# A change to a kernel

A Trainium2 kernel in Tile for eight cores. Each change is traced through the code before it is run; then its result is given, and at the end why.

## The inputs

From the reference program:

~~~python
kernel_name = 'mk_seq_preln_d1_jaxref_r4_bbb792'
~~~

The reference program's inputs, by name, type and shape, before any split over the cores:

~~~text
L0_attn_x: bfloat16 [1, 2048, 512]
L0_attn_ln1_g: bfloat16 [512]
L0_attn_ln1_b: bfloat16 [512]
L0_attn_ln2_g: bfloat16 [512]
L0_attn_ln2_b: bfloat16 [512]
L0_attn_tm_decay: bfloat16 [512]
L0_attn_tm_first: bfloat16 [512]
L0_attn_tm_mk: bfloat16 [1, 1, 512]
L0_attn_tm_mv: bfloat16 [1, 1, 512]
L0_attn_tm_mr: bfloat16 [1, 1, 512]
L0_attn_Wk: bfloat16 [512, 512]
L0_attn_Wv: bfloat16 [512, 512]
L0_attn_Wr: bfloat16 [512, 512]
L0_attn_Wo: bfloat16 [512, 512]
L0_attn_cm_mk: bfloat16 [1, 1, 512]
L0_attn_cm_mr: bfloat16 [1, 1, 512]
L0_attn_Wkey: bfloat16 [2048, 512]
L0_attn_Wval: bfloat16 [512, 2048]
L0_attn_Wcr: bfloat16 [512, 512]
L0_ffn_w_gate_up: bfloat16 [4096, 512]
L0_ffn_w_down: bfloat16 [512, 2048]
~~~

## The kernel

This version passes the check below.

~~~python
import numpy as np
import concourse.bass as bass
from concourse import mybir
from concourse.libnrt import PhysicalAddress, get_dma_mask_from_physical, logical_to_physical_core_id
from concourse.masks import make_identity
DT = mybir.dt.bfloat16
F32 = mybir.dt.float32
ALU = mybir.AluOpType
ACTF = mybir.ActivationFunctionType
EPS = 1e-5
G8 = [list(range(8))]
def input_shard_spec():
    return {}
def core_rank_and_root(arm):
    rank = arm.logical % 8
    root = logical_to_physical_core_id(arm.logical - rank, arm.node_id_4, trn_type="TRN2")
    return rank, PhysicalAddress.from_phys(root), get_dma_mask_from_physical(arm.pa.phys, root)
def kernel(tc, ins, outs):
    nc = tc.nc
    x = ins["L0_attn_x"]
    out = outs[0]
    with (
        tc.sbuf_pool(name="const", bufs=1) as cp,
        tc.sbuf_pool(name="wts", bufs=1) as wp,
        tc.sbuf_pool(name="acts", bufs=1) as ap,
        tc.sbuf_pool(name="work", bufs=2) as kp,
        tc.psum_pool(name="ps", bufs=7) as pp,
        tc.psum_pool(name="psm", bufs=1) as pm,
    ):
        ident = cp.tile([128, 128], DT, name="ident")
        make_identity(nc, ident[:])
        def psum(name, shape=(128, 512), dt=F32):
            return pp.tile(list(shape), dt, name=name, tag="ps")
        mask_d = nc.inline_tensor(
            np.concatenate([np.zeros((1, 128)), np.ones((7, 128))]).astype(np.float32), name="mask_c"
        )
        c8 = np.zeros((8, 28), np.float32)
        for k in range(4):
            c8[0:4, k] = c8[4:8, 4 + k] = 1.0 / 512
            c8[k, 8 + 2 * k : 10 + 2 * k] = 1, 0
            c8[4 + k, 8 + 2 * k : 10 + 2 * k] = 0, 1
            c8[k, 16 + 2 * k : 18 + 2 * k] = -1, 0
            c8[4 + k, 16 + 2 * k : 18 + 2 * k] = 1, -1
            c8[4 + k, 24 + k] = 1
        c8_d = nc.inline_tensor(c8, name="c8_c")
        misc = pm.tile([128, 512], F32, name="misc")
        xh = ap.tile([8, 128], DT, name="xh")
        xt = [ap.tile([128, 512], DT, name=f"x{h}") for h in range(2)]
        names = [["ln1_g", "ln1_b", "tm_mr", "tm_mv"], ["ln2_g", "ln2_b", "cm_mk", "cm_mr"]]
        prm = [[cp.tile([128, 128], DT, name=f"prm{s}{i}") for i in range(4)] for s in range(2)]
        for s, i in ((0, 0), (0, 1), (0, 2), (0, 3), (1, 0), (1, 1), (1, 2), (1, 3)):
            nc.vector.memset(prm[s][i][:], 0.0)
        def load_param(eng, s, i):
            v = ins["L0_attn_" + names[s][i]]
            v = v[:] if len(v.shape) == 1 else v[0, 0, :]
            eng.dma_start(out=prm[s][i][0:4, :], in_=v.rearrange("(c p) -> c p", p=128))
        def wt(name, src, rows, cols):
            t = wp.tile([128, cols // 128, rows], DT, name=name)
            nc.sync.dma_start_transpose(out=t[:], in_=src)
            return t
        wr = [wt("wr0", ins["L0_attn_Wr"][0:256, :], 256, 512)]
        nc.scalar.preload_act_table_set("silu_and_others")
        h8 = cp.tile([8, 28], F32, name="h8")
        nc.gpsimd.dma_start(out=h8[:], in_=c8_d[:, :])
        load_param(nc.sync, 0, 0)
        load_param(nc.sync, 0, 2)
        load_param(nc.gpsimd, 0, 3)
        load_param(nc.gpsimd, 0, 1)
        pid = nc.scalar.partition_id()
        nc.scalar.dma_start(out=xt[0][:], in_=x[0, bass.ds(pid * 256, 128), :])
        nc.scalar.dma_start(
            out=xh[:], in_=x[0, bass.ds(((pid + 7) & 7) * 256 + 254, 2), :].rearrange("r (k p) -> (r k) p", k=4)
        )
        nc.scalar.dma_start(out=xt[1][:], in_=x[0, bass.ds(pid * 256 + 128, 128), :])
        load_param(nc.scalar, 1, 0)
        mask = cp.tile([128, 1], F32, name="mask")
        nc.gpsimd.dma_start(
            out=mask[:], in_=mask_d[bass.ds(nc.gpsimd.partition_id(), 1), :].rearrange("a p -> p a")
        )
        nhalf = cp.tile([128, 1], F32, name="nhalf")
        nc.vector.memset(nhalf[:], -0.5)
        avg = cp.tile([128, 128], F32, name="avg")
        nc.vector.memset(avg[:], 1.0 / 512)
        def warm_up(n):
            for i in range(n):
                nc.tensor.matmul(misc[:, 0:128], ident[:], ident[:], start=True, stop=True)
        wr.append(wt("wr1", ins["L0_attn_Wr"][256:512, :], 256, 512))
        wv = wt("wv", ins["L0_attn_Wv"][:, :], 512, 512)
        wo = wt("wo", ins["L0_attn_Wo"][:, :], 512, 512)
        wkey = [wt(f"wkey{j}", ins["L0_attn_Wkey"][1024 * j : 1024 * j + 1024, :], 1024, 512) for j in range(2)]
        wcr = wt("wcr", ins["L0_attn_Wcr"][:, :], 512, 512)
        wval = [wt(f"wval{j}", ins["L0_attn_Wval"][:, 1024 * j : 1024 * j + 1024], 512, 1024) for j in range(2)]
        wg, wu = [], []
        for j in range(2):
            wg.append(wt(f"wg{j}", ins["L0_ffn_w_gate_up"][1024 * j : 1024 * j + 1024, :], 1024, 512))
            wu.append(wt(f"wu{j}", ins["L0_ffn_w_gate_up"][2048 + 1024 * j : 2048 + 1024 * j + 1024, :], 1024, 512))
        wd = [wt(f"wd{j}", ins["L0_ffn_w_down"][:, 1024 * j : 1024 * j + 1024], 512, 1024) for j in range(2)]
        ET = mybir.EngineType
        with tc.manual_schedule(engines={ET.PE, ET.DVE, ET.Activation, ET.Pool}):
            par, parm, mixb = [None] * 2, [None] * 2, [[None] * 2 for _ in range(2)]
            def params(s):
                pps = misc[:, 128 + 16 * s : 144 + 16 * s]
                for i in range(4):
                    c = 128 + 16 * s + 4 * i
                    nc.tensor.matmul(misc[:, c : c + 4], prm[s][i][:], ident[:, 0:4], start=True, stop=True)
                return pps
            def keep_params(s, pps):
                par[s] = cp.tile([128, 16], F32, name=f"par{s}")
                nc.scalar.copy(par[s][:], pps)
            ohm = cp.tile([128, 4, 130], DT, name="ohm")
            sel8 = cp.tile([128, 2, 4], DT, name="sel8")
            turner = cp.tile([128, 258], DT, name="turner")
            def spreads():
                nc.vector.tensor_copy(turner[:, 2:130], ident[:])
                nc.vector.memset(turner[:, 0:2], 0.0)
                nc.vector.tensor_tensor(turner[:, 130:258], ident[:], turner[:, 1:129], ALU.subtract)
            def spread(s, i, nm):
                ps = psum(nm)
                for k in range(4):
                    nc.tensor.matmul(
                        ps[:, 128 * k : 128 * k + 128],
                        ident[:, k : k + 1].to_broadcast([128, 128]),
                        prm[s][i][:],
                        start=True,
                        stop=True,
                    )
                return ps
            def keep(ps, nm):
                t = cp.tile([128, 512], DT, name=nm)
                nc.scalar.copy(t[:], ps[:])
                return t
            def mix_weights(s, i):
                mixb[s][i] = cp.tile([128, 4, 128], DT, name=f"mixb{s}{i}")
                nc.gpsimd.tensor_copy(
                    mixb[s][i][:], par[s][:, 8 + 4 * i : 12 + 4 * i].unsqueeze(2).to_broadcast([128, 4, 128])
                )
            def masked_params(s):
                parm[s] = cp.tile([128, 8], F32, name=f"parm{s}")
                nc.vector.tensor_scalar(parm[s][:], par[s][:, 0:8], mask[:], None, ALU.mult)
            def aggregate(st, n, nm):
                mv = kp.tile([128, 2], F32, name=f"mv{nm}")
                nc.vector.bn_aggr(mv[:n], st[:n].rearrange("p a b -> p (a b)"))
                return mv
            def moments(srcs, n, nm):
                st = kp.tile([128, len(srcs), 6], F32, name=f"st{nm}")
                for i, src in enumerate(srcs):
                    nc.vector.bn_stats(st[:n, i, :], src)
                return aggregate(st, n, nm)
            def stats(srcs, n, e, nm):
                return finish_stats(moments(srcs, n, nm), n, e, nm)
            def finish_stats(mv, n, e, nm):
                ve = kp.tile([128, 1], F32, name=f"ve{nm}")
                rs = kp.tile([128, 1], F32, name=f"rs{nm}")
                nc.vector.tensor_scalar(ve[:n], mv[:n, 1:2], e, None, ALU.add)
                nc.gpsimd.tensor_tensor(rs[:n], ve[:n], nhalf[:n], ALU.pow)
                return mv, rs
            def first_scale(var, n, nm, of=1.0):
                ve = kp.tile([128, 1], F32, name=f"ve{nm}")
                rs = [kp.tile([128, 1], F32, name=f"rs{nm}{i}") for i in range(2)]
                nc.vector.tensor_scalar(ve[:n], var, (1.0 + EPS) * of, EPS * EPS, ALU.mult, ALU.add)
                nc.gpsimd.tensor_tensor(rs[0][:n], ve[:n], nhalf[:n], ALU.pow)
                return rs
            def second_variance(var, n, nm, of=1.0):
                ve = kp.tile([128, 1], F32, name=f"vf{nm}")
                nc.vector.tensor_scalar(ve[:n], var, 0.25 * of, 0.25 * EPS, ALU.mult, ALU.add)
                return ve
            def neg_mean(mv, rs, n, i, nm):
                t = kp.tile([128, 1], F32, name=f"nm{nm}")
                nc.vector.scalar_tensor_tensor(t[:n], mv[:n, 0:1], -1.0, rs[i][:n], ALU.mult, ALU.mult)
                return t
            def affine(dst, src, n, nmr, rs, i):
                nc.scalar.activation(dst, src, ACTF.Identity, bias=nmr[:n], scale=rs[i][:n])
            def normed(src, n, mv, rs, nm):
                z = kp.tile([128, 512], DT, name=f"z{nm}")
                nc.vector.tensor_scalar(z[:n], src, mv[:n, 0:1], rs[:n], ALU.subtract, ALU.mult)
                return z
            def flip(z):
                zps = [psum("zp", (128, 2, 128), DT) for _ in range(2)]
                for k in range(4):
                    nc.tensor.transpose(zps[k // 2][:, k % 2, :], z[:, 128 * k : 128 * k + 128], ident[:])
                return zps
            def turn_gain(zt, c0, xg, dt, first=True):
                for k in range(4):
                    nc.tensor.matmul(
                        zt[k // 2][:, k % 2, 0 : c0 + 129],
                        xg[:, 128 * k : 128 * k + 128],
                        dt[:, 1 - c0 : 130],
                        start=first and k % 2 == 0,
                        stop=False,
                    )
            def turn_bias(zt, c0, s, rows, first=False):
                for k in range(4):
                    nc.tensor.matmul(
                        zt[k // 2][:, k % 2, 0 : c0 + 129],
                        prm[s][1][:],
                        rows(k),
                        start=first and k % 2 == 0,
                        stop=False,
                    )
            def turn_mix(zt, c0, xm, dt, last=False):
                for k in range(4):
                    nc.tensor.matmul(
                        zt[k // 2][:, k % 2, c0 : c0 + 128],
                        xm[:, 128 * k : 128 * k + 128],
                        dt[:, 130:258],
                        start=False,
                        stop=last and k % 2 == 1,
                    )
            def scaled_turner(rs, nm):
                dt = kp.tile([128, 258], DT, name=f"dt{nm}")
                nc.vector.tensor_scalar(dt[:], turner[:], rs[:], None, ALU.mult)
                return dt
            def centred(dst, src, mv, gain):
                nc.vector.scalar_tensor_tensor(dst[:], src, mv[:, 0:1], gain[:], ALU.subtract, ALU.mult)
            def two_banks(nm):
                return [psum(nm, (128, 2, 256)) for _ in range(2)]
            def put(dst, c0, zps, s, between=()):
                if s is None:
                    nc.vector.tensor_copy(dst[:, 0:2, c0 : c0 + 128], zps[0][:])
                    nc.scalar.copy(dst[:, 2:4, c0 : c0 + 128], zps[1][:])
                    return
                p = par[s]
                todo = list(between)
                for k in (0, 2, 1, 3):
                    d, zk, g, b = dst[:, k, c0 : c0 + 128], zps[k // 2][:, k % 2, :], p[:, k : k + 1], p[:, 4 + k : 5 + k]
                    if k < 2:
                        nc.vector.tensor_scalar(d, zk, g, b, ALU.mult, ALU.add)
                        if todo:
                            todo.pop(0)()
                    else:
                        nc.scalar.activation(d, zk, ACTF.Identity, bias=b, scale=g)
            def cols(t, s, j, n):
                return t[s][:, 4 * j : 4 * j + 4].unsqueeze(2).to_broadcast([128, 4, n])
            def diff(d, h, n, ks=slice(0, 4)):
                nc.vector.tensor_tensor(d[:, ks, 0:n], h[:, ks, 1 : n + 1], h[:, ks, 0:n], ALU.subtract)
            def mix(dst, h, d, mb, between=None):
                t = kp.tile([128, 4, 128], DT, name="mixt")
                nc.vector.tensor_tensor(t[:], d[:], mb[:], ALU.mult)
                if between:
                    between()
                nc.vector.tensor_tensor(dst[:], t[:], h[:, :, 0:128], ALU.add)
            hT = ap.tile([128, 4, 129], DT, name="hT")
            dT = ap.tile([128, 4, 128], DT, name="dT")
            mrA = ap.tile([128, 4, 130], DT, name="mrA")
            mvA = ap.tile([128, 4, 129], DT, name="mvA")
            mrB = ap.tile([128, 4, 128], DT, name="mrB")
            mvB = ap.tile([128, 4, 128], DT, name="mvB")
            rvT = ap.tile([128, 4, 257], DT, name="rvT")
            x0 = [ap.tile([128, 512], DT, name=f"x0_{h}") for h in range(2)]
            h2T = ap.tile([128, 4, 129], DT, name="h2T")
            d2T = ap.tile([128, 4, 128], DT, name="d2T")
            mkh = [ap.tile([128, 4, 129 - h], DT, name=f"mk{h}") for h in range(2)]
            mch = [ap.tile([128, 4, 128], DT, name=f"mc{h}") for h in range(2)]
            x2 = [ap.tile([128, 512], F32, name=f"x2_{h}") for h in range(2)]
            xx2 = [ap.tile([128, 512], F32, name=f"xx2_{h}") for h in range(2)]
            def proj(w, m, n, pss):
                for b in range(4):
                    for k in range(4):
                        nc.tensor.matmul(
                            pss[b // 2][:, b % 2, 0:n],
                            w[b // 2][:, k, 128 * (b % 2) : 128 * (b % 2) + 128]
                            if type(w) is list
                            else w[:, k, 128 * b : 128 * b + 128],
                            m[:, k, 0:n],
                            start=k == 0,
                            stop=k == 3,
                        )
                return pss
            def gate_r(rps, n, q):
                th = kp.tile([128, 2, 129], DT, name=f"th{q}")
                nc.scalar.activation(th[:, :, 0:n], rps[q][:, :, 0:n], ACTF.Tanh, scale=0.5)
                return [th]
            def gated(ths, vps, c0, n, qs=(0, 1)):
                for q in qs:
                    nc.vector.scalar_tensor_tensor(
                        rvT[:, 2 * q : 2 * q + 2, c0 : c0 + n], ths[q][:, :, 0:n], 1.0, vps[q][:, :, 0:n], ALU.add, ALU.mult
                    )
            def out_proj(h):
                c0 = 1 + 128 * h
                ops = [psum("op", (128, 256)) for _ in range(2)]
                for i in range(2):
                    f = slice(256 * i, 256 * i + 256)
                    nc.tensor.matmul(ops[i][:], ident[:], x0[h][:, f], start=True, stop=False)
                    for k in range(4):
                        nc.tensor.matmul(ops[i][:], rvT[:, k, c0 : c0 + 128], wo[:, k, f], start=False, stop=k == 3)
                return ops
            def ln2_moments(h, ops, st, i):
                nc.vector.bn_stats(st[:, i, :], ops[i][:])
                nc.scalar.copy(x2[h][:, 256 * i : 256 * i + 256], ops[i][:])
            warm_up(20)
            spreads()
            nc.vector.tensor_copy(sel8[:], ident[:, 0:4].unsqueeze(1).to_broadcast([128, 2, 4]))
            nc.vector.tensor_copy(ohm[:], ident[:, 0:4].unsqueeze(2).to_broadcast([128, 4, 130]))
            m0 = moments([xt[0][:]], 128, "a0")
            rb = [kp.tile([128, 128], DT, name=f"rb{i}") for i in range(2)]
            nc.gpsimd.tensor_tensor(rb[0][:], prm[0][1][:], prm[0][2][:], ALU.mult)
            r0 = first_scale(m0[:, 1:2], 128, "a0")
            nc.gpsimd.tensor_tensor(rb[1][:], prm[0][1][:], prm[0][3][:], ALU.mult)
            junk = kp.tile([8, 128], F32, name="junk")
            tot = kp.tile([8, 1], F32, name="tot")
            neg = kp.tile([8, 1], F32, name="neg")
            ssq = kp.tile([8, 1], F32, name="ssq")
            m8, v8 = misc[0:8, 160:161], misc[0:8, 161:162]
            nc.scalar.activation(junk[:], xh[:], ACTF.Identity, accum_out=tot[:])
            g_ps = spread(0, 0, "g_ps")
            nc.tensor.matmul(m8, h8[:, 0:8], tot[:], start=True, stop=True)
            nc.vector.tensor_scalar(neg[:], m8, -1.0, None, ALU.mult)
            ve0 = second_variance(m0[:, 1:2], 128, "a0")
            mr_ps = spread(0, 2, "mr_ps")
            nc.scalar.activation(junk[:], xh[:], ACTF.Square, bias=neg[:], accum_out=ssq[:])
            mr_bc = keep(mr_ps, "mr_bc")
            mv_ps = spread(0, 3, "mv_ps")
            p8 = psum("p8")
            for i, r in enumerate((0, 2, 3)):
                nc.tensor.matmul(
                    p8[0:8, 128 * i : 128 * i + 128],
                    sel8[:].rearrange("p h k -> p (h k)"),
                    prm[0][r][:],
                    start=True,
                    stop=True,
                )
            nc.tensor.matmul(v8, h8[:, 0:8], ssq[:], start=True, stop=True)
            xg = ap.tile([128, 512], DT, name="xg")
            xm = [ap.tile([128, 512], DT, name=f"xm{i}") for i in range(2)]
            centred(xg, xt[0][:], m0, g_ps)
            dt0 = scaled_turner(r0[0], "0")
            veh = kp.tile([8, 1], F32, name="veh")
            rh = kp.tile([8, 1], F32, name="rh")
            vh2 = kp.tile([8, 1], F32, name="vh2")
            rh2 = kp.tile([8, 1], F32, name="rh2")
            nc.vector.tensor_scalar(veh[:], v8, 1.0 + EPS, EPS * EPS, ALU.mult, ALU.add)
            a8 = kp.tile([8, 128], DT, name="a8")
            b8 = [kp.tile([8, 128], DT, name=f"b8{i}") for i in range(2)]
            cr = kp.tile([128, 4], DT, name="cr")
            inv = kp.tile([128, 1], F32, name="inv")
            nc.gpsimd.tensor_tensor(rh[:], veh[:], nhalf[:8], ALU.pow)
            nc.gpsimd.tensor_scalar(inv[:], mask[:], -1.0, 1.0, ALU.mult, ALU.add)
            nc.gpsimd.tensor_tensor(cr[:], ident[:, 0:4], inv[:].to_broadcast([128, 4]), ALU.mult)
            zr, zv = two_banks("zr"), two_banks("zv")
            turn_gain(zr, 1, xg, dt0)
            turn_gain(zv, 1, xg, dt0)
            pps0 = params(0)
            nc.vector.tensor_tensor(xm[0][:], xg[:], mr_bc[:], ALU.mult)
            nc.vector.scalar_tensor_tensor(a8[:], xh[:], neg[:], p8[0:8, 0:128], ALU.add, ALU.mult)
            nc.vector.tensor_tensor(ohm[:, :, 1], ohm[:, :, 1], mask[:].to_broadcast([128, 4]), ALU.mult)
            mv_bc = keep(mv_ps, "mv_bc")
            keep_params(0, pps0)
            de = kp.tile([8, 16], DT, name="de")
            def edges(zt, i):
                for k in range(4):
                    z = zt[k // 2][:, k % 2, :]
                    nc.tensor.matmul(z[:, 0:2], a8[:], de[:, 2 * k : 2 * k + 2], start=False, stop=False)
                    nc.tensor.matmul(z[:, 0:2], b8[i][:], de[:, 8 + 2 * k : 10 + 2 * k], start=False, stop=k % 2 == 1)
            def corrections(zt, i):
                for k in range(4):
                    nc.tensor.matmul(
                        zt[k // 2][:, k % 2, 1:2], rb[i][:], cr[:, k : k + 1], start=False, stop=False
                    )
            turn_mix(zr, 1, xm[0], dt0)
            nc.vector.tensor_tensor(b8[0][:], a8[:], p8[0:8, 128:256], ALU.mult)
            nc.vector.tensor_scalar(de[:], h8[:, 8:24], rh[:], mask[:8], ALU.mult, ALU.mult)
            for i in (2, 3, 1):
                load_param(nc.gpsimd, 1, i)
            nc.gpsimd.tensor_tensor(r0[1][:], ve0[:], nhalf[:], ALU.pow)
            mix_weights(0, 0)
            turn_bias(zr, 1, 0, lambda k: ohm[:, k, :])
            turn_bias(zv, 1, 0, lambda k: ohm[:, k, :])
            corrections(zr, 0)
            edges(zr, 0)
            corrections(zv, 1)
            nc.vector.tensor_tensor(xm[1][:], xg[:], mv_bc[:], ALU.mult)
            nc.vector.tensor_tensor(b8[1][:], a8[:], p8[0:8, 256:384], ALU.mult)
            turn_mix(zv, 1, xm[1], dt0)
            edges(zv, 1)
            nc.vector.tensor_copy(mrA[:, 0:2, :], zr[0][:, :, 0:130])
            nc.scalar.copy(mrA[:, 2:4, :], zr[1][:, :, 0:130])
            nc.vector.tensor_copy(mvA[:, 0:2, :], zv[0][:, :, 0:129])
            nc.scalar.copy(mvA[:, 2:4, :], zv[1][:, :, 0:129])
            st1 = kp.tile([128, 1, 6], F32, name="sta1")
            nc.vector.bn_stats(st1[:, 0, :], xt[1][:])
            rps0 = proj(wr, mrA, 129, two_banks("rp"))
            nm0 = neg_mean(m0, r0, 128, 1, "0")
            nc.vector.tensor_scalar(vh2[:], v8, 0.25, 0.25 * EPS, ALU.mult, ALU.add)
            nc.gpsimd.tensor_tensor(rh2[:], vh2[:], nhalf[:8], ALU.pow)
            nmh = kp.tile([8, 1], F32, name="nmh")
            m1 = aggregate(st1, 128, "a1")
            r1 = first_scale(m1[:, 1:2], 128, "a1")
            ve1 = second_variance(m1[:, 1:2], 128, "a1")
            nc.gpsimd.tensor_tensor(r1[1][:], ve1[:], nhalf[:], ALU.pow)
            nc.gpsimd.tensor_copy(hT[:, :, 0], mrA[:, :, 129])
            sel1 = cp.tile([8, 4], DT, name="sel1")
            nc.gpsimd.tensor_copy(sel1[:], h8[:, 24:28])
            mix_weights(0, 1)
            vps0 = proj(wv, mvA, 129, two_banks("vp"))
            g2_ps = spread(1, 0, "g2_ps")
            mk_ps = spread(1, 2, "mk_ps")
            pps1 = params(1)
            ths0 = gate_r(rps0, 129, 0) + gate_r(rps0, 129, 1)
            affine(x0[0][:], xt[0][:], 128, nm0, r0, 1)
            nc.vector.tensor_tensor(nmh[:], neg[:], rh2[:], ALU.mult)
            x0h = kp.tile([8, 128], DT, name="x0h")
            nc.scalar.activation(x0h[:], xh[:], ACTF.Identity, bias=nmh[:], scale=rh2[:])
            keep_params(1, pps1)
            gated(ths0, vps0, 0, 129, (0,))
            z = normed(xt[1][:], 128, m1, r1[0], "b")
            gated(ths0, vps0, 0, 129, (1,))
            zps = flip(z)
            nm1 = neg_mean(m1, r1, 128, 1, "1")
            masked_params(1)
            put(hT, 1, zps, 0)
            diff(dT, hT, 128, slice(0, 2))
            g2_bc = keep(g2_ps, "g2_bc")
            mk_bc = keep(mk_ps, "mr_bc")
            opA = out_proj(0)
            ohp = misc[:, 164:168]
            nc.tensor.matmul(ohp, x0h[:], sel1[:], start=True, stop=False)
            for b in range(4):
                for k in range(4):
                    nc.tensor.matmul(
                        misc[:, 164 + b : 165 + b],
                        wo[:, k, 128 * b : 128 * b + 128],
                        rvT[:, k, 0:1],
                        start=False,
                        stop=b == 3 and k == 3,
                    )
            rps1, zk = two_banks("rp"), two_banks("zk")
            turn_bias(zk, 0, 1, lambda k: ident[:, k : k + 1].to_broadcast([128, 129]), True)
            x2h = kp.tile([128, 4], F32, name="x2h")
            sumh = kp.tile([128, 1], F32, name="sumh")
            meanh, varh = misc[:, 168:169], misc[:, 169:170]
            dh = kp.tile([128, 4], F32, name="dh")
            sqh = kp.tile([128, 4], F32, name="sqh")
            ssh = kp.tile([128, 1], F32, name="ssh")
            stA = kp.tile([128, 2, 6], F32, name="stb0")
            om = kp.tile([128, 4], F32, name="om")
            dm = kp.tile([128, 4], F32, name="dm")
            nb = kp.tile([128, 4], F32, name="nb")
            ln2_moments(0, opA, stA, 0)
            diff(dT, hT, 128, slice(2, 4))
            nc.gpsimd.tensor_scalar(om[:], par[1][:, 8:12], -1.0, 1.0, ALU.mult, ALU.add)
            nc.gpsimd.tensor_tensor(dm[:], par[1][:, 12:16], par[1][:, 8:12], ALU.subtract)
            nc.gpsimd.tensor_tensor(nb[:], parm[1][:, 4:8], par[1][:, 4:8], ALU.subtract)
            tv = ap.tile([128, 4, 128], DT, name="tv")
            nc.gpsimd.tensor_tensor(tv[:], dT[:], mixb[0][1][:], ALU.mult)
            mix(
                mrB,
                hT,
                dT,
                mixb[0][0],
                lambda: nc.vector.tensor_scalar(x2h[:], ohp, 1.0, 0.0, ALU.mult, ALU.add, accum_out=sumh[:]),
            )
            nc.tensor.matmul(meanh, avg[:], sumh[:], start=True, stop=True)
            ln2_moments(0, opA, stA, 1)
            nc.vector.tensor_scalar(dh[:], x2h[:], meanh, None, ALU.subtract)
            mA = aggregate(stA, 128, "b0")
            nc.vector.scalar_tensor_tensor(sqh[:], dh[:], 1.0, dh[:], ALU.mult, ALU.mult, accum_out=ssh[:])
            mA, rA = finish_stats(mA, 128, 4 * EPS, "b0")
            xg2 = ap.tile([128, 512], DT, name="xg")
            proj(wr, mrB, 128, rps1)
            nc.tensor.matmul(varh, avg[:], ssh[:], start=True, stop=True)
            ths1 = gate_r(rps1, 128, 0) + gate_r(rps1, 128, 1)
            affine(x0[1][:], xt[1][:], 128, nm1, r1, 1)
            nc.vector.tensor_tensor(mvB[:], tv[:], hT[:, :, 0:128], ALU.add)
            vps1 = proj(wv, mvB, 128, two_banks("vp"))
            xm2 = ap.tile([128, 512], DT, name="xm0")
            dg = kp.tile([128, 4], F32, name="dg")
            vareh = kp.tile([128, 1], F32, name="vareh")
            rsh = kp.tile([128, 1], F32, name="rsh")
            eh = kp.tile([128, 2, 4], F32, name="eh")
            centred(xg2, x2[0][:], mA, g2_bc)
            dt2 = scaled_turner(rA, "2")
            nc.vector.tensor_scalar(vareh[:], varh, 4 * EPS, None, ALU.add)
            turn_gain(zk, 0, xg2, dt2, False)
            nc.vector.tensor_tensor(xm2[:], xg2[:], mk_bc[:], ALU.mult)
            nc.vector.tensor_tensor(dg[:], dh[:], parm[1][:, 0:4], ALU.mult)
            turn_mix(zk, 0, xm2, dt2, True)
            nc.gpsimd.tensor_tensor(rsh[:], vareh[:], nhalf[:], ALU.pow)
            nc.gpsimd.tensor_tensor(sqh[:], dg[:], rsh[:].to_broadcast([128, 4]), ALU.mult)
            nc.gpsimd.tensor_tensor(sqh[:], sqh[:], nb[:], ALU.add)
            nc.gpsimd.tensor_tensor(eh[:, 0, :], om[:], sqh[:], ALU.mult)
            nc.gpsimd.tensor_tensor(eh[:, 1, :], dm[:], sqh[:], ALU.mult)
            mix_weights(1, 0)
            mix_weights(1, 1)
            zd = two_banks("zd")
            for k in range(4):
                nc.tensor.matmul(
                    zd[k // 2][:, k % 2, 0:128],
                    xg2[:, 128 * k : 128 * k + 128],
                    dt2[:, 130:258],
                    start=k % 2 == 0,
                    stop=k % 2 == 1,
                )
            gated(ths1, vps1, 129, 128)
            opB = out_proj(1)
            for q in range(2):
                nc.scalar.copy(mkh[0][:, 2 * q : 2 * q + 2, :], zk[q][:, :, 0:129])
            nc.vector.tensor_tensor(mkh[0][:, :, 0], mkh[0][:, :, 0], eh[:, 0, :], ALU.add)
            nc.gpsimd.tensor_copy(h2T[:, :, 0], mkh[0][:, :, 128])
            stB = kp.tile([128, 2, 6], F32, name="stb1")
            for i in range(2):
                ln2_moments(1, opB, stB, i)
            mB, rB = finish_stats(aggregate(stB, 128, "b1"), 128, 4 * EPS, "b1")
            def recept_input(ks):
                for k in ks:
                    nc.vector.scalar_tensor_tensor(
                        mch[0][:, k, :],
                        zd[k // 2][:, k % 2, 0:128],
                        dm[:, k : k + 1],
                        mkh[0][:, k, 0:128],
                        ALU.mult,
                        ALU.add,
                    )
            recept_input((0, 1, 2))
            zb = normed(x2[1][:], 128, mB, rB, "b")
            recept_input((3,))
            nc.vector.tensor_tensor(mch[0][:, :, 0], mch[0][:, :, 0], eh[:, 1, :], ALU.subtract)
            kkT = ap.tile([128, 16, 256], DT, name="kkT")
            thc = [ap.tile([128, 512], F32, name=f"thc{h}") for h in range(2)]
            def key(h, j, between={}):
                for q in range(2):
                    kps = psum("kps")
                    for b4 in range(4):
                        if (q, b4) in between:
                            between[q, b4]()
                        b = 4 * q + b4
                        for k in range(4):
                            nc.tensor.matmul(
                                kps[:, 128 * b4 : 128 * b4 + 128],
                                wkey[j][:, k, 128 * b : 128 * b + 128],
                                mkh[h][:, k, 0:128],
                                start=k == 0,
                                stop=k == 3,
                            )
                    bb = 8 * j + 4 * q
                    nc.scalar.activation(
                        kkT[:, bb : bb + 4, 128 * h : 128 * h + 128], kps[:].rearrange("p (b t) -> p b t", b=4), ACTF.Silu
                    )
            def recept(h):
                cps = psum("cps")
                for k in range(4):
                    nc.tensor.matmul(cps[:], mch[h][:, k, :], wcr[:, k, :], start=k == 0, stop=k == 3)
                nc.scalar.activation(thc[h][:], cps[:], ACTF.Tanh, scale=0.5)
            y = [ap.tile([128, 512], F32, name=f"y{h}") for h in range(2)]
            z3T = ap.tile([128, 4, 256], DT, name="z3T")
            def value(h, vps, ks, between=None):
                for k in ks:
                    if k == 13 and between:
                        between()
                    nc.tensor.matmul(
                        vps[:], kkT[:, k, 128 * h : 128 * h + 128], wval[k // 8][:, k % 8, :], start=k == 0, stop=k == 15
                    )
            def ln3(h, vps):
                sk = kp.tile([128, 512], F32, name="sk")
                nc.vector.scalar_tensor_tensor(sk[:], thc[h][:], 1.0, vps[:], ALU.add, ALU.mult)
                nc.vector.scalar_tensor_tensor(y[h][:], sk[:], 0.5, xx2[h][:], ALU.mult, ALU.add)
                mv, rs = stats([y[h][:]], 128, EPS, "c%d" % h)
                return normed(y[h][:], 128, mv, rs, "c")
            key(0, 0)
            key(0, 1, {(1, 1): lambda: put(h2T, 1, flip(zb), 1)})
            diff(d2T, h2T, 128)
            mix(mkh[1], h2T, d2T, mixb[1][0])
            recept(0)
            mix(mch[1], h2T, d2T, mixb[1][1])
            for h in range(2):
                nc.vector.scalar_tensor_tensor(xx2[h][:], x2[h][:], 0.5, xt[h][:], ALU.mult, ALU.add)
            vA = psum("vps")
            value(0, vA, range(8))
            key(1, 0)
            key(1, 1)
            value(0, vA, range(8, 16))
            recept(1)
            zA = ln3(0, vA)
            vB = psum("vps")
            value(1, vB, range(16), lambda: put(z3T, 0, flip(zA), None))
            zB = ln3(1, vB)
            aT = ap.tile([128, 16, 256], DT, name="aT")
            def gated_up(h, j):
                for q in range(2):
                    gps = psum("gps")
                    ups = psum("ups")
                    for ps, w in ((gps, wg[j]), (ups, wu[j])):
                        for b4 in range(4):
                            b = 4 * q + b4
                            for k in range(4):
                                nc.tensor.matmul(
                                    ps[:, 128 * b4 : 128 * b4 + 128],
                                    w[:, k, 128 * b : 128 * b + 128],
                                    z3T[:, k, 128 * h : 128 * h + 128],
                                    start=k == 0,
                                    stop=k == 3,
                                )
                    sg = kp.tile([128, 512], DT, name="sg")
                    nc.scalar.activation(sg[:], gps[:], ACTF.Silu)
                    bb = 8 * j + 4 * q
                    nc.vector.tensor_tensor(
                        aT[:, bb : bb + 4, 128 * h : 128 * h + 128],
                        sg[:].rearrange("p (b t) -> p b t", b=4),
                        ups[:].rearrange("p (b t) -> p b t", b=4),
                        ALU.mult,
                    )
            pieces = [(0, 0, 512), (1, 0, 256), (1, 256, 256)]
            ov = out[0, :, :].rearrange("(r h p) f -> h p r f", r=8, h=2)
            every = [ap.tile([128, 8, n], DT, name=f"every{i}") for i, (h, c, n) in enumerate(pieces)]
            def down(h, c, n):
                dps = psum("dps")
                for k in range(16):
                    nc.tensor.matmul(
                        dps[:, 0:n],
                        aT[:, k, 128 * h : 128 * h + 128],
                        wd[k // 8][:, k % 8, c : c + n],
                        start=k == 0,
                        stop=k == 15,
                    )
                res = ap.tile([128, n], DT, name=f"res{h}{c}")
                nc.vector.tensor_tensor(res[:], dps[:, 0:n], y[h][:, c : c + n], ALU.add)
                return res
            gated_up(0, 0)
            zps = flip(zB)
            put(z3T, 128, zps, None)
            gated_up(0, 1)
            gated_up(1, 0)
            res = [down(*pieces[0])]
            gated_up(1, 1)
            res += [down(*p) for p in pieces[1:]]
            with tc.collective(replica_groups=G8, shared_outs=[e[:] for e in every], sems=len(every)) as cc:
                for arm in tc.SwitchCoreId([ET.Pool, ET.SP]):
                    rank, root, engines = core_rank_and_root(arm)
                    for i, r in enumerate(res):
                        cc.remote_dma(
                            every[i][:, rank, :],
                            r[:],
                            remote_sem=cc.sems[i],
                            pid=root.pnc,
                            routing_id=root.rid,
                            dma_engine_mask=engines,
                        )
                    if rank == 0:
                        for i, (h, c, n) in enumerate(pieces):
                            arrivals = 0
                            for q in range(8):
                                src = logical_to_physical_core_id(arm.logical + q, arm.node_id_4, trn_type="TRN2")
                                arrivals += bin(get_dma_mask_from_physical(src, root.phys)).count("1")
                            cc.wait_inc(cc.sems[i], arrivals, acquire=[every[i][:]])
                            nc.sync.dma_start(out=ov[h][:, :, c : c + n], in_=every[i][:])
~~~

## The check

Each version is built for the chip and then run in the instruction-level simulator with its race detector on. The run must end, and the outputs must be finite and agree with the reference within bounds. A version can fail by a data race, a semaphore race, a deadlock, NaN or inf, wrong values, a read of memory that it has not written, or a refusal by the build. The simulator fills memory that was never written with NaN and refuses most reads of bytes that still belong to an earlier tile. Tile gives a tile its slot at its first write; tiles of one tag take their slots in the order in which the code first writes them, while other ready work may be reordered; a deadlock over slots is found when the kernel is built. The race detector takes semaphore waits and drains, with what follows from them, as order. Queue order serves between TensorE's matmuls and transposes, except in the row-tile case below; on another engine it does not order a compute instruction's write after an earlier compute instruction's read, whatever the distance. It also counts as data races, when nothing orders them, two engines on one PSUM bank and 32-partition quadrant, reads included; two matmuls from different row tiles of one tiling mode into one bank and quadrant; and two Pool instructions in which different Q7 cores both read or both write the same 16 partitions, the cores being counted from each operand's start partition. A wait on an engine's compute instruction covers its earlier compute instructions. Most reads of SBUF or PSUM bytes last written under another tensor's name are refused, padding included.

## Change 1, to the kernel above

~~~diff
--- before.py
+++ after.py
@@ -34,7 +34,7 @@
         mask_d = nc.inline_tensor(
             np.concatenate([np.zeros((1, 128)), np.ones((7, 128))]).astype(np.float32), name="mask_c"
         )
-        c8 = np.zeros((8, 28), np.float32)
+        c8 = np.zeros((8, 36), np.float32)
         for k in range(4):
             c8[0:4, k] = c8[4:8, 4 + k] = 1.0 / 512
             c8[k, 8 + 2 * k : 10 + 2 * k] = 1, 0
@@ -42,6 +42,7 @@
             c8[k, 16 + 2 * k : 18 + 2 * k] = -1, 0
             c8[4 + k, 16 + 2 * k : 18 + 2 * k] = 1, -1
             c8[4 + k, 24 + k] = 1
+            c8[0:4, 28 + k] = c8[4:8, 32 + k] = -1.0 / 512
         c8_d = nc.inline_tensor(c8, name="c8_c")
         misc = pm.tile([128, 512], F32, name="misc")
         xh = ap.tile([8, 128], DT, name="xh")
@@ -60,7 +61,7 @@
             return t
         wr = [wt("wr0", ins["L0_attn_Wr"][0:256, :], 256, 512)]
         nc.scalar.preload_act_table_set("silu_and_others")
-        h8 = cp.tile([8, 28], F32, name="h8")
+        h8 = cp.tile([8, 36], F32, name="h8")
         nc.gpsimd.dma_start(out=h8[:], in_=c8_d[:, :])
         load_param(nc.sync, 0, 0)
         load_param(nc.sync, 0, 2)
@@ -79,7 +80,7 @@
         )
         nhalf = cp.tile([128, 1], F32, name="nhalf")
         nc.vector.memset(nhalf[:], -0.5)
-        avg = cp.tile([128, 128], F32, name="avg")
+        avg = cp.tile([128, 128], DT, name="avg")
         nc.vector.memset(avg[:], 1.0 / 512)
         def warm_up(n):
             for i in range(n):
@@ -253,8 +254,10 @@
             mch = [ap.tile([128, 4, 128], DT, name=f"mc{h}") for h in range(2)]
             x2 = [ap.tile([128, 512], F32, name=f"x2_{h}") for h in range(2)]
             xx2 = [ap.tile([128, 512], F32, name=f"xx2_{h}") for h in range(2)]
-            def proj(w, m, n, pss):
+            def proj(w, m, n, pss, between={}):
                 for b in range(4):
+                    if b in between:
+                        between[b]()
                     for k in range(4):
                         nc.tensor.matmul(
                             pss[b // 2][:, b % 2, 0:n],
@@ -287,6 +290,14 @@
             def ln2_moments(h, ops, st, i):
                 nc.vector.bn_stats(st[:, i, :], ops[i][:])
                 nc.scalar.copy(x2[h][:, 256 * i : 256 * i + 256], ops[i][:])
+            def split(t, nm):
+                d = kp.tile([128, 2], DT, name=f"split{nm}")
+                nc.gpsimd.tensor_copy(d[:, 0:1], t[:])
+                nc.gpsimd.tensor_tensor(d[:, 1:2], t[:], d[:, 0:1], ALU.subtract)
+                return d
+            def average(dst, d):
+                for i in range(2):
+                    nc.tensor.matmul(dst, avg[:], d[:, i : i + 1], start=i == 0, stop=i == 1)
             warm_up(20)
             spreads()
             nc.vector.tensor_copy(sel8[:], ident[:, 0:4].unsqueeze(1).to_broadcast([128, 2, 4]))
@@ -295,7 +306,6 @@
             rb = [kp.tile([128, 128], DT, name=f"rb{i}") for i in range(2)]
             nc.gpsimd.tensor_tensor(rb[0][:], prm[0][1][:], prm[0][2][:], ALU.mult)
             r0 = first_scale(m0[:, 1:2], 128, "a0")
-            nc.gpsimd.tensor_tensor(rb[1][:], prm[0][1][:], prm[0][3][:], ALU.mult)
             junk = kp.tile([8, 128], F32, name="junk")
             tot = kp.tile([8, 1], F32, name="tot")
             neg = kp.tile([8, 1], F32, name="neg")
@@ -303,13 +313,13 @@
             m8, v8 = misc[0:8, 160:161], misc[0:8, 161:162]
             nc.scalar.activation(junk[:], xh[:], ACTF.Identity, accum_out=tot[:])
             g_ps = spread(0, 0, "g_ps")
-            nc.tensor.matmul(m8, h8[:, 0:8], tot[:], start=True, stop=True)
-            nc.vector.tensor_scalar(neg[:], m8, -1.0, None, ALU.mult)
-            ve0 = second_variance(m0[:, 1:2], 128, "a0")
+            nc.tensor.matmul(m8, h8[:, 28:36], tot[:], start=True, stop=True)
+            nc.scalar.copy(neg[:], m8)
             mr_ps = spread(0, 2, "mr_ps")
             nc.scalar.activation(junk[:], xh[:], ACTF.Square, bias=neg[:], accum_out=ssq[:])
             mr_bc = keep(mr_ps, "mr_bc")
             mv_ps = spread(0, 3, "mv_ps")
+            nc.tensor.matmul(v8, h8[:, 0:8], ssq[:], start=True, stop=True)
             p8 = psum("p8")
             for i, r in enumerate((0, 2, 3)):
                 nc.tensor.matmul(
@@ -319,16 +329,15 @@
                     start=True,
                     stop=True,
                 )
-            nc.tensor.matmul(v8, h8[:, 0:8], ssq[:], start=True, stop=True)
             xg = ap.tile([128, 512], DT, name="xg")
             xm = [ap.tile([128, 512], DT, name=f"xm{i}") for i in range(2)]
             centred(xg, xt[0][:], m0, g_ps)
+            veh = kp.tile([8, 1], F32, name="veh")
+            nc.vector.tensor_scalar(veh[:], v8, 1.0 + EPS, EPS * EPS, ALU.mult, ALU.add)
             dt0 = scaled_turner(r0[0], "0")
-            veh = kp.tile([8, 1], F32, name="veh")
             rh = kp.tile([8, 1], F32, name="rh")
             vh2 = kp.tile([8, 1], F32, name="vh2")
             rh2 = kp.tile([8, 1], F32, name="rh2")
-            nc.vector.tensor_scalar(veh[:], v8, 1.0 + EPS, EPS * EPS, ALU.mult, ALU.add)
             a8 = kp.tile([8, 128], DT, name="a8")
             b8 = [kp.tile([8, 128], DT, name=f"b8{i}") for i in range(2)]
             cr = kp.tile([128, 4], DT, name="cr")
@@ -336,15 +345,14 @@
             nc.gpsimd.tensor_tensor(rh[:], veh[:], nhalf[:8], ALU.pow)
             nc.gpsimd.tensor_scalar(inv[:], mask[:], -1.0, 1.0, ALU.mult, ALU.add)
             nc.gpsimd.tensor_tensor(cr[:], ident[:, 0:4], inv[:].to_broadcast([128, 4]), ALU.mult)
+            nc.gpsimd.tensor_tensor(rb[1][:], prm[0][1][:], prm[0][3][:], ALU.mult)
             zr, zv = two_banks("zr"), two_banks("zv")
             turn_gain(zr, 1, xg, dt0)
             turn_gain(zv, 1, xg, dt0)
-            pps0 = params(0)
             nc.vector.tensor_tensor(xm[0][:], xg[:], mr_bc[:], ALU.mult)
             nc.vector.scalar_tensor_tensor(a8[:], xh[:], neg[:], p8[0:8, 0:128], ALU.add, ALU.mult)
             nc.vector.tensor_tensor(ohm[:, :, 1], ohm[:, :, 1], mask[:].to_broadcast([128, 4]), ALU.mult)
             mv_bc = keep(mv_ps, "mv_bc")
-            keep_params(0, pps0)
             de = kp.tile([8, 16], DT, name="de")
             def edges(zt, i):
                 for k in range(4):
@@ -359,56 +367,58 @@
             turn_mix(zr, 1, xm[0], dt0)
             nc.vector.tensor_tensor(b8[0][:], a8[:], p8[0:8, 128:256], ALU.mult)
             nc.vector.tensor_scalar(de[:], h8[:, 8:24], rh[:], mask[:8], ALU.mult, ALU.mult)
+            turn_bias(zr, 1, 0, lambda k: ohm[:, k, :])
+            corrections(zr, 0)
+            turn_bias(zv, 1, 0, lambda k: ohm[:, k, :])
+            edges(zr, 0)
+            pps0 = params(0)
+            keep_params(0, pps0)
             for i in (2, 3, 1):
-                load_param(nc.gpsimd, 1, i)
-            nc.gpsimd.tensor_tensor(r0[1][:], ve0[:], nhalf[:], ALU.pow)
-            mix_weights(0, 0)
-            turn_bias(zr, 1, 0, lambda k: ohm[:, k, :])
-            turn_bias(zv, 1, 0, lambda k: ohm[:, k, :])
-            corrections(zr, 0)
-            edges(zr, 0)
+                load_param(nc.scalar, 1, i)
             corrections(zv, 1)
             nc.vector.tensor_tensor(xm[1][:], xg[:], mv_bc[:], ALU.mult)
             nc.vector.tensor_tensor(b8[1][:], a8[:], p8[0:8, 256:384], ALU.mult)
+            ve0 = second_variance(m0[:, 1:2], 128, "a0")
+            nc.vector.tensor_scalar(vh2[:], v8, 0.25, 0.25 * EPS, ALU.mult, ALU.add)
+            nc.gpsimd.tensor_tensor(r0[1][:], ve0[:], nhalf[:], ALU.pow)
+            nc.gpsimd.tensor_tensor(rh2[:], vh2[:], nhalf[:8], ALU.pow)
+            mix_weights(0, 0)
+            mix_weights(0, 1)
             turn_mix(zv, 1, xm[1], dt0)
             edges(zv, 1)
             nc.vector.tensor_copy(mrA[:, 0:2, :], zr[0][:, :, 0:130])
             nc.scalar.copy(mrA[:, 2:4, :], zr[1][:, :, 0:130])
+            st1 = kp.tile([128, 2, 6], F32, name="sta1")
+            nc.vector.bn_stats(st1[:, 0, :], xt[1][:, 0:256])
             nc.vector.tensor_copy(mvA[:, 0:2, :], zv[0][:, :, 0:129])
             nc.scalar.copy(mvA[:, 2:4, :], zv[1][:, :, 0:129])
-            st1 = kp.tile([128, 1, 6], F32, name="sta1")
-            nc.vector.bn_stats(st1[:, 0, :], xt[1][:])
+            nc.vector.bn_stats(st1[:, 1, :], xt[1][:, 256:512])
             rps0 = proj(wr, mrA, 129, two_banks("rp"))
-            nm0 = neg_mean(m0, r0, 128, 1, "0")
-            nc.vector.tensor_scalar(vh2[:], v8, 0.25, 0.25 * EPS, ALU.mult, ALU.add)
-            nc.gpsimd.tensor_tensor(rh2[:], vh2[:], nhalf[:8], ALU.pow)
             nmh = kp.tile([8, 1], F32, name="nmh")
             m1 = aggregate(st1, 128, "a1")
+            nm0 = neg_mean(m0, r0, 128, 1, "0")
             r1 = first_scale(m1[:, 1:2], 128, "a1")
+            nc.vector.tensor_tensor(nmh[:], neg[:], rh2[:], ALU.mult)
             ve1 = second_variance(m1[:, 1:2], 128, "a1")
             nc.gpsimd.tensor_tensor(r1[1][:], ve1[:], nhalf[:], ALU.pow)
-            nc.gpsimd.tensor_copy(hT[:, :, 0], mrA[:, :, 129])
             sel1 = cp.tile([8, 4], DT, name="sel1")
             nc.gpsimd.tensor_copy(sel1[:], h8[:, 24:28])
-            mix_weights(0, 1)
             vps0 = proj(wv, mvA, 129, two_banks("vp"))
             g2_ps = spread(1, 0, "g2_ps")
-            mk_ps = spread(1, 2, "mk_ps")
-            pps1 = params(1)
             ths0 = gate_r(rps0, 129, 0) + gate_r(rps0, 129, 1)
             affine(x0[0][:], xt[0][:], 128, nm0, r0, 1)
-            nc.vector.tensor_tensor(nmh[:], neg[:], rh2[:], ALU.mult)
             x0h = kp.tile([8, 128], DT, name="x0h")
             nc.scalar.activation(x0h[:], xh[:], ACTF.Identity, bias=nmh[:], scale=rh2[:])
-            keep_params(1, pps1)
             gated(ths0, vps0, 0, 129, (0,))
             z = normed(xt[1][:], 128, m1, r1[0], "b")
             gated(ths0, vps0, 0, 129, (1,))
             zps = flip(z)
+            mk_ps = spread(1, 2, "mk_ps")
+            pps1 = params(1)
+            nc.vector.tensor_copy(hT[:, :, 0], mrA[:, :, 129])
             nm1 = neg_mean(m1, r1, 128, 1, "1")
-            masked_params(1)
             put(hT, 1, zps, 0)
-            diff(dT, hT, 128, slice(0, 2))
+            keep_params(1, pps1)
             g2_bc = keep(g2_ps, "g2_bc")
             mk_bc = keep(mk_ps, "mr_bc")
             opA = out_proj(0)
@@ -435,33 +445,35 @@
             om = kp.tile([128, 4], F32, name="om")
             dm = kp.tile([128, 4], F32, name="dm")
             nb = kp.tile([128, 4], F32, name="nb")
-            ln2_moments(0, opA, stA, 0)
-            diff(dT, hT, 128, slice(2, 4))
+            nc.scalar.copy(x2[0][:, 0:256], opA[0][:])
+            halves = [slice(0, 2), slice(2, 4)]
+            for ks in halves:
+                diff(dT, hT, 128, ks)
+            tv = ap.tile([128, 4, 128], DT, name="tv")
+            nc.gpsimd.tensor_tensor(tv[:], dT[:], mixb[0][1][:], ALU.mult)
+            tr = ap.tile([128, 4, 128], DT, name="tr")
+            for ks in halves:
+                nc.vector.tensor_tensor(tr[:, ks, :], dT[:, ks, :], mixb[0][0][:, ks, :], ALU.mult)
+            for ks in halves:
+                nc.vector.tensor_tensor(mrB[:, ks, :], tr[:, ks, :], hT[:, ks, 0:128], ALU.add)
+            masked_params(1)
             nc.gpsimd.tensor_scalar(om[:], par[1][:, 8:12], -1.0, 1.0, ALU.mult, ALU.add)
             nc.gpsimd.tensor_tensor(dm[:], par[1][:, 12:16], par[1][:, 8:12], ALU.subtract)
             nc.gpsimd.tensor_tensor(nb[:], parm[1][:, 4:8], par[1][:, 4:8], ALU.subtract)
-            tv = ap.tile([128, 4, 128], DT, name="tv")
-            nc.gpsimd.tensor_tensor(tv[:], dT[:], mixb[0][1][:], ALU.mult)
-            mix(
-                mrB,
-                hT,
-                dT,
-                mixb[0][0],
-                lambda: nc.vector.tensor_scalar(x2h[:], ohp, 1.0, 0.0, ALU.mult, ALU.add, accum_out=sumh[:]),
-            )
-            nc.tensor.matmul(meanh, avg[:], sumh[:], start=True, stop=True)
+            nc.vector.bn_stats(stA[:, 0, :], opA[0][:])
+            nc.vector.tensor_scalar(x2h[:], ohp, 1.0, 0.0, ALU.mult, ALU.add, accum_out=sumh[:])
+            sum2 = split(sumh, "m")
             ln2_moments(0, opA, stA, 1)
+            nc.vector.tensor_tensor(mvB[:], tv[:], hT[:, :, 0:128], ALU.add)
+            mA, rA = finish_stats(aggregate(stA, 128, "b0"), 128, 4 * EPS, "b0")
+            xg2 = ap.tile([128, 512], DT, name="xg")
+            proj(wr, mrB, 128, rps1, {2: lambda: average(meanh, sum2)})
             nc.vector.tensor_scalar(dh[:], x2h[:], meanh, None, ALU.subtract)
-            mA = aggregate(stA, 128, "b0")
             nc.vector.scalar_tensor_tensor(sqh[:], dh[:], 1.0, dh[:], ALU.mult, ALU.mult, accum_out=ssh[:])
-            mA, rA = finish_stats(mA, 128, 4 * EPS, "b0")
-            xg2 = ap.tile([128, 512], DT, name="xg")
-            proj(wr, mrB, 128, rps1)
-            nc.tensor.matmul(varh, avg[:], ssh[:], start=True, stop=True)
+            ssq2 = split(ssh, "v")
             ths1 = gate_r(rps1, 128, 0) + gate_r(rps1, 128, 1)
             affine(x0[1][:], xt[1][:], 128, nm1, r1, 1)
-            nc.vector.tensor_tensor(mvB[:], tv[:], hT[:, :, 0:128], ALU.add)
-            vps1 = proj(wv, mvB, 128, two_banks("vp"))
+            vps1 = proj(wv, mvB, 128, two_banks("vp"), {2: lambda: average(varh, ssq2)})
             xm2 = ap.tile([128, 512], DT, name="xm0")
             dg = kp.tile([128, 4], F32, name="dg")
             vareh = kp.tile([128, 1], F32, name="vareh")
@@ -556,29 +568,30 @@
                 mv, rs = stats([y[h][:]], 128, EPS, "c%d" % h)
                 return normed(y[h][:], 128, mv, rs, "c")
             key(0, 0)
-            key(0, 1, {(1, 1): lambda: put(h2T, 1, flip(zb), 1)})
+            key(0, 1, {(0, 2): lambda: put(h2T, 1, flip(zb), 1)})
             diff(d2T, h2T, 128)
             mix(mkh[1], h2T, d2T, mixb[1][0])
             recept(0)
             mix(mch[1], h2T, d2T, mixb[1][1])
             for h in range(2):
                 nc.vector.scalar_tensor_tensor(xx2[h][:], x2[h][:], 0.5, xt[h][:], ALU.mult, ALU.add)
-            vA = psum("vps")
-            value(0, vA, range(8))
             key(1, 0)
             key(1, 1)
-            value(0, vA, range(8, 16))
+            vA = psum("vps")
+            value(0, vA, range(16))
             recept(1)
             zA = ln3(0, vA)
             vB = psum("vps")
             value(1, vB, range(16), lambda: put(z3T, 0, flip(zA), None))
             zB = ln3(1, vB)
             aT = ap.tile([128, 16, 256], DT, name="aT")
-            def gated_up(h, j):
+            def gated_up(h, j, between={}):
                 for q in range(2):
                     gps = psum("gps")
                     ups = psum("ups")
                     for ps, w in ((gps, wg[j]), (ups, wu[j])):
+                        if (q, ps is ups) in between:
+                            between[q, ps is ups]()
                         for b4 in range(4):
                             b = 4 * q + b4
                             for k in range(4):
@@ -614,11 +627,9 @@
                 res = ap.tile([128, n], DT, name=f"res{h}{c}")
                 nc.vector.tensor_tensor(res[:], dps[:, 0:n], y[h][:, c : c + n], ALU.add)
                 return res
-            gated_up(0, 0)
-            zps = flip(zB)
-            put(z3T, 128, zps, None)
+            gated_up(0, 0, {(1, True): lambda: put(z3T, 128, flip(zB), None)})
+            gated_up(1, 0)
             gated_up(0, 1)
-            gated_up(1, 0)
             res = [down(*pieces[0])]
             gated_up(1, 1)
             res += [down(*p) for p in pieces[1:]]
~~~

### Trace

1. Hunks in order.
   - `c8`/`h8` grow from 28 to 36 columns; columns 28:36 hold -1/512.
   - `avg` becomes bf16.
   - `proj` gets `between`; new `split` (tags `splitm`, `splitv`) and `average` (misc bank).
   - `rb[1]` moves later on Pool.
   - `neg` comes from `h8[:, 28:36]` and a ScalarE copy; the `v8` matmul goes before `p8`; `veh` goes before `dt0`.
   - `params(0)`/`keep_params(0)` move past `edges(zr, 0)`; three parameter loads go to the scalar queue.
   - `ve0`, `vh2`, `nmh` and `mix_weights(0, 1)` move; `sta1` becomes [128,2,6].
   - `mk_ps`, `params(1)` go after `flip(z)`; the `hT` column 0 copy goes to VectorE.
   - The mix for `mrB` is opened into halves through a new tile `tr`.
   - `meanh`, `varh` use `average` inside `proj`.
   - The flip in `key(0, 1)` moves to (0,2); `value(0, ...)` becomes one run; the `zB` flip goes inside `gated_up(0, 0)`; `gated_up(1, 0)` and `(0, 1)` swap.

2. Is `neg` right? For k=0..3, `c8[0:4, 28 + k] = c8[4:8, 32 + k] = -1.0 / 512`, last index 35 < 36. Output row m<4 sums `tot` over rows 0-3, row m>=4 over rows 4-7, times -1/512, which is the old negated mean. `h8` is filled whole by its DMA, and `sel1` still takes 24:28. ScalarE may read PSUM, and Tile orders the copy before `Square`.

3. Does `v8` before `p8` lock PE? ScalarE runs Identity, `neg` (waits for `m8`), Square. None waits for a PE instruction after `v8`. The v8 write also follows the `m8` read in the shared bank. `vh2` reads `v8` later: misc column 161. `params(0)` writes 128:144 with `start=True`, which clears bits and not data, so column 161 survives.

4. Accumulation in zr/zv. `turn_gain` sets start on k=0 and k=2 only, opening each bank. The zr order is gain, mix, bias, corrections, edges; the zv order is gain, bias, corrections, mix, edges. No other start falls in those banks, because `params(0)` targets misc. The closing stop is still in `edges` for k odd.

5. Scalars moved on Pool and VectorE. `par[0]` is assigned by `keep_params(0)` before both `mix_weights(0, .)`. `ve0` and `vh2` precede their pows; `nm0` reads `r0[1]` afterwards; `nmh` reads `neg` and `rh2`, both written earlier. `rb[1]` precedes `corrections(zv, 1)`. `st1` has both 256-wide entries written before `aggregate`, with equal counts, so the moments match a 512-wide one.

6. `split`: Pool writes `d[:, 0:1]` as bf16, then the remainder in `d[:, 1:2]`. Could an error show? 1/512 is exact in bf16, and two bf16 terms leave about 2^-17 relative error. Both operands start at partition 0 and each core handles its own 16 partitions; all memory is SBUF. Both columns are written before `average` reads them. The 2-byte offset of the second column is a legal bf16 start.

7. `average`: i=0 has start, i=1 accumulates. Both matmuls are adjacent on PE, so no misc start falls between. The earlier `ohp` group (17 matmuls, one start) is also unbroken, since `params(1)` runs before it. Its start may clear bits, but `ohp` data lives on until `x2h` reads it. At b=2 in `proj`, the open group is in neither bank: b=1 ended at k=3.

8. Cycle through `meanh`? PE at b=2 waits for Pool's `sum2`, which waits for VectorE's `x2h`, which waits for `ohp`, earlier on PE. VectorE reaches `dh` after `mvB` (needs `tv`, earlier on Pool than the split) and `finish_stats`, and only then waits for PE. For `varh`: `ssq2` follows `ssh`, which needs `meanh` only; the pow for `rA` precedes it on Pool. No cycle. `om`, `dm`, `nb` ahead of the split need `par[1]` and `parm[1]`, both earlier.

9. PSUM slots, 7. First writes: g, mr, mv, p8, zr×2, zv×2: the eighth needs one of them free, and `centred` frees `g_ps` before `turn_gain` can start. Later: g2, zp×2, mk make four; `keep_params(1)` waits for `params(1)`, then `keep` frees g2 and mk. Then op×2, zk×2, rp×2 make six; vp×2 come after op can free, because bn_stats and the copies of `opA` need nothing later on PE. zd×2 come with zk×2, vp×2 and rp freed by `gate_r`. Enough.

10. `key` at (0,2): one kps half written, two zp, and at most zd×2 and older kps that drain by Silu. ScalarE's `put` half comes before that kps's Silu, and needs only `flip(zb)`, ahead on PE. `zb` depends on opB alone. `gated_up` at (1, True): gps, two zp, then ups; ups is first written after zp, in code order. `z3T` columns 128:256 are written while h=0 reads 0:128. `gated_up(1, 0)` follows that put. `down(0, ...)` still follows both `gated_up(0, .)`.

11. `mrB` halves: `diff` for 0:2 and 2:4 covers `dT`; `tr` halves are written before they are read. `hT[:, :, 0]` is copied by VectorE from `mrA[:, :, 129]`, written by both copies earlier, before `diff` reads it. `mk_bc` reuses tag `mr_bc`; the old reader `xm[0]` is earlier. `prm[1][1..3]` were zeroed before the loads, and Tile orders them.

12. Does SBUF space still hold? Bytes per partition, rounded to 32: const 11776; weights 98304; acts 77248 including `tr` 1024; work 12224×2 = 24448. The sum is 211776 against about 212,800, leaving about 1,000. The version before totals 210784. It fits by this count, though hidden small constants cannot be counted from the printed lines.

13. Weighing: no certain fault appears. The riskiest new access is the pair of misc matmuls in `average`, closed by `start=i == 0` with both adjacent on PE; the next risk is the narrow space margin. A pass is the forecast.

Verdict before the run: it passes the check (chance of passing: 83 in 100).

### Result

The version passed the check.

## Why change 1 passed

A near version read memory that it had not written, or went out of bounds:

~~~text
concourse.bass_interp.WorkerFailure: Worker process crashed during simulation: 1 (exit code 1), 2 (exit code 1), 3 (exit code 1), 4 (exit code 1), 5 (exit code 1), 6 (exit code 1), 7 (exit code 1), 8 (exit code 1)
Worker 1 raised RuntimeError: Attempt to read data for psum tensor misc_117 (id: 1) accessed memory that's uninitialized
(The other workers' errors are in this exception's `raised`, and on stderr.)
~~~

From that version to this one:

~~~diff
--- before.py
+++ after.py
@@ -467,9 +467,9 @@
             nc.vector.tensor_tensor(mvB[:], tv[:], hT[:, :, 0:128], ALU.add)
             mA, rA = finish_stats(aggregate(stA, 128, "b0"), 128, 4 * EPS, "b0")
+            xg2 = ap.tile([128, 512], DT, name="xg")
+            proj(wr, mrB, 128, rps1, {2: lambda: average(meanh, sum2)})
             nc.vector.tensor_scalar(dh[:], x2h[:], meanh, None, ALU.subtract)
             nc.vector.scalar_tensor_tensor(sqh[:], dh[:], 1.0, dh[:], ALU.mult, ALU.mult, accum_out=ssh[:])
             ssq2 = split(ssh, "v")
-            xg2 = ap.tile([128, 512], DT, name="xg")
-            proj(wr, mrB, 128, rps1, {2: lambda: average(meanh, sum2)})
             ths1 = gate_r(rps1, 128, 0) + gate_r(rps1, 128, 1)
             affine(x0[1][:], xt[1][:], 128, nm1, r1, 1)
~~~

The easiest place to break was the average of the halo column. `proj(wr, mrB, 128, rps1, {2: lambda: average(meanh, sum2)})` is the only code that writes `meanh`, column 168 of `misc`. In this version the call stands before `nc.vector.tensor_scalar(dh[:], x2h[:], meanh, None, ALU.subtract)`, so the matmuls are recorded first and Tile makes the VectorE read wait for them.

In the near version the `dh`, `sqh` and `split(ssh, "v")` lines stood above that `proj` call. The read was recorded with no earlier writer of column 168, so no wait held it behind `average`. Before that point `misc` is written only in columns 0:128 (`warm_up`), 128:160 (`params`), 160 and 161 (`m8`, `v8`) and 164:168 (`ohp`). Column 168 was empty. The message, a read of "psum tensor misc_117" that is "uninitialized", names no instruction. The order of these lines is all that differs, and among them only the `dh` line reads `misc`, so it is the read that failed.

The deciding rule comes from the code order and the message: a lambda passed to `proj` writes at the call, not where its operands are prepared. The `varh` pair is also in order: its `average` runs inside the second `proj`, before `vareh` reads it.

On a chip. No chip run of this version is shown, and a pass in the simulator leaves that open.

The trace in hindsight. The forecast was right. Step 8 comes nearest to the deciding point: it has VectorE reach `dh` and "only then waits for PE", which presumes `average` is recorded first. It tests for a cycle and never quotes that the `proj` call precedes the `dh` line. Step 13 picks `average` as riskiest but closes it with `start=i == 0`, which guards accumulation, not the first read.

One count in step 9 is false: "g2, zp×2, mk make four" leaves out rp×2 and vp×2, first written just before; together they are eight for seven slots. `mk` is safe because `gate_r` frees the rp banks.

The space sums in step 12 recount to 211776 and about 1,000. The pass settles its doubt about hidden constants.

To carry over. When a matmul is moved into a callback run inside another helper, check that the helper's call stands in the code before the first read of the PSUM columns it fills.
